# A change to a kernel

A Trainium2 kernel in Tile for eight cores. Each change is traced through the code before it is run; then its result is given, and at the end why.

## The inputs

From the reference program:

~~~python
kernel_name = 'mk_cond_resid_d1_seqx_r2_e96b3f'
_drawn_inputs = setup_float32
def setup_float32(seed: int=0):
    np.random.seed(seed)
    _w = jnp.asarray
    def _rec_inputs():
        import jax
        import jax.numpy as jnp
        _rk = jax.random.key(0)
        x = -0.0003929 + 0.9999 * jax.random.normal(jax.random.fold_in(_rk, 1), (128, 128, 512), jnp.float32)
        _lenS = 128 - jax.random.randint(jax.random.fold_in(_rk, 7), (128,), 0, max(1, 128 // 4) + 1, jnp.int32)
        _lenS2 = 128 - jax.random.randint(jax.random.fold_in(_rk, 8), (128,), 0, max(1, 128 // 4) + 1, jnp.int32)
        cond_2048 = 0.00782532 + 1.00527 * jax.random.normal(jax.random.fold_in(_rk, 11), (128, 1024), jnp.float32)
        return (x, cond_2048)
    x, cond_2048 = _rec_inputs()
    def _L0_cond_setup():
        import jax, jax.numpy as jnp
        import numpy as np
        B, S, D_MODEL, D_INNER, D_STATE = (4, 2048, 512, 1024, 16)
        key = jax.random.key(0)
        ks = jax.random.split(key, 12)
        inp = {'x': jax.random.normal(ks[0], (B, S, D_MODEL), jnp.float32), 't_emb': jax.random.normal(ks[1], (B, D_INNER), jnp.float32), 'W_in': jax.random.normal(ks[2], (2 * D_INNER, D_MODEL), jnp.float32) * 0.02, 'W_conv': jax.random.normal(ks[3], (D_INNER, 1, 4), jnp.float32) * 0.1, 'b_conv': jnp.zeros((D_INNER,), jnp.float32), 'ln_g': jnp.ones((D_INNER,), jnp.float32), 'ln_b': jnp.zeros((D_INNER,), jnp.float32), 'W_xproj': jax.random.normal(ks[4], (3 * D_STATE, D_INNER), jnp.float32) * 0.02, 'W_dt': jax.random.normal(ks[5], (D_STATE, D_STATE), jnp.float32) * 0.01, 'b_dt': jax.random.uniform(ks[6], (D_STATE,), jnp.float32) * 0.1, 'A_log': jax.random.normal(ks[7], (D_STATE,), jnp.float32) * 0.1, 'D': jnp.ones((D_INNER,), jnp.float32) * 0.1, 'W_out': jax.random.normal(ks[8], (D_MODEL, D_INNER), jnp.float32) * 0.02}
        return inp
    _L0_cond_all = _L0_cond_setup()
    _L0_cond_in = {k: v for k, v in _L0_cond_all.items() if k in ('W_in', 'W_conv', 'b_conv', 'ln_g', 'ln_b', 'W_xproj', 'W_dt', 'b_dt', 'A_log', 'D', 'W_out')}
    del _L0_cond_all
    return {'x': x, 'cond_2048': cond_2048, 'L0_cond_W_in': _L0_cond_in['W_in'], 'L0_cond_W_conv': _L0_cond_in['W_conv'], 'L0_cond_b_conv': _L0_cond_in['b_conv'], 'L0_cond_ln_g': _L0_cond_in['ln_g'], 'L0_cond_ln_b': _L0_cond_in['ln_b'], 'L0_cond_W_xproj': _L0_cond_in['W_xproj'], 'L0_cond_W_dt': _L0_cond_in['W_dt'], 'L0_cond_b_dt': _L0_cond_in['b_dt'], 'L0_cond_A_log': _L0_cond_in['A_log'], 'L0_cond_D': _L0_cond_in['D'], 'L0_cond_W_out': _L0_cond_in['W_out']}
def setup_float32(seed=0):
    import zlib
    import numpy as np
    out = dict(_drawn_inputs(seed))
    spreads = {'L0_cond_b_conv': (0.0, 0.1),
     'L0_cond_ln_g': (1.0, 0.2),
     'L0_cond_ln_b': (0.0, 0.1),
     'L0_cond_D': (0.10000000149011612, 0.6)}
    factors = {'L0_cond_W_dt': 34.564, 'L0_cond_b_dt': 27.367, 'L0_cond_A_log': 8.0}
    for name, (base, spread) in spreads.items():
        noise = np.random.default_rng([zlib.crc32(name.encode()), seed]).standard_normal(out[name].shape)
        drawn = base * np.exp(spread * noise) if base else spread * noise
        out[name] = jnp.asarray(drawn.astype(out[name].dtype))
    for name, factor in factors.items():
        out[name] = (out[name] * factor).astype(out[name].dtype)
    return out
def setup_inputs():
    return {k: jnp.asarray(v).astype(jnp.bfloat16) for k, v in setup_float32(0).items()}
~~~

## The kernel

This version passes the check below.

~~~python
from contextlib import ExitStack
import ml_dtypes
import numpy as np
import concourse.bass as bass
from concourse import mybir
from concourse.dve_ops import TENSOR_ADD_SAT
F32 = mybir.dt.float32
F16 = mybir.dt.float16
BF16 = mybir.dt.bfloat16
ACT = mybir.ActivationFunctionType
ALU = mybir.AluOpType
NB = 16
S = 128
DM = 512
DI = 1024
TB = 16
NK = S // TB
PREFIX = "L0_cond_"
def input_shard_spec():
    eight = ("core_a", "core_b", "hbm")
    return {"x": (eight, None, None), "cond_2048": (eight, None)}
def _constants():
    p = np.arange(128)
    j, tq, b = p // 32, (p // 8) % 4, p % 8
    t = tq * 4 + j
    dp = np.zeros((128, 4, 128), np.float16)
    for s in range(4):
        dp[(p + 32 * s) % 128, s, p] = 1
    pi = np.zeros((128, 128), np.float32)
    pi[p, t * 8 + b] = 1
    m48 = np.zeros((128, 48), np.float32)
    m48[:32, :32] = np.eye(32)
    rep = np.zeros((128, 128), np.float32)
    rep[p[:16], :] = (np.arange(128)[None, :] % 16 == np.arange(16)[:, None])
    first = [("idb", np.eye(128)), ("piT", pi.T)]
    half = [
        ("dp", dp.reshape(128, 512)),
        ("mtok", b[:, None] == np.arange(8)),
        ("rt", t[:, None] == np.arange(16)),
        ("mbd", (p // 16)[:, None] == np.arange(8)),
        ("mt4", tq[:, None] == np.arange(4)),
        ("m32", (p % 32)[:, None] == np.arange(32)),
    ]
    brain = [
        ("pi", pi),
        ("m48", m48),
        ("rep", rep),
    ]
    return first, half, brain
def kernel(tc, ins, outs):
    nc = tc.nc
    ctx = ExitStack()
    with ctx:
        _body(ctx, tc, nc, ins, outs)
def _body(ctx, tc, nc, ins, outs):
    x, cond = ins["x"], ins["cond_2048"]
    W = {k[len(PREFIX):]: v for k, v in ins.items() if k.startswith(PREFIX)}
    out = outs[0]
    cst = ctx.enter_context(tc.sbuf_pool(name="cst", bufs=1))
    wrk = ctx.enter_context(tc.sbuf_pool(name="wrk", bufs=2))
    hp = ctx.enter_context(tc.sbuf_pool(name="hp", bufs=16))
    pu = ctx.enter_context(tc.psum_pool(name="pu", bufs=3))
    pb = ctx.enter_context(tc.psum_pool(name="pb", bufs=2))
    C = {}
    parts3 = _constants()
    def load_const(i, nm, dt, npdt, eng):
        arr = np.concatenate([np.asarray(v, np.float32) for _, v in parts3[i]], axis=1).astype(npdt)
        t_ = cst.tile(list(arr.shape), dt, name="k_" + nm)
        eng.dma_start(out=t_[:], in_=nc.inline_tensor(arr, name="c_" + nm)[:])
        o = 0
        for n, v in parts3[i]:
            C[n] = t_[:, o:o + v.shape[1]]
            o += v.shape[1]
    early = [True]
    flip = [0]
    def bank(dtype=F32):
        n = 512 if dtype == F32 else 1024
        if early[0]:
            flip[0] += 1
            if flip[0] % 5 > 1:
                return pu.tile([128, 2 * n], dtype, name="u", tag="u")[:, 0:n]
        return pb.tile([128, n], dtype, name="bank", tag="bank")[:, :]
    WT = []
    def fetch_win(r):
        wt = hp.tile([128, 2, DM], BF16, name="wt", tag="h0", bufs=16)
        nc.sync.dma_start(out=wt[:], in_=W["W_in"][r * 128:(r + 2) * 128, :].rearrange("(a p) d -> p a d", p=128))
        WT.append((r, wt))
    ones = hp.tile([128, 128], F16, name="ones", tag="h1", bufs=16)
    nc.vector.memset(ones[:], 1.0)
    gb = cst.tile([128, DI], BF16, name="gb")
    nc.vector.memset(gb[:], 0.0)
    half = cst.tile([128, 2], F32, name="half")
    nc.vector.memset(half[:], 0.5)
    warm = cst.tile([128, 2], F32, name="warm")
    load_const(0, "ci", BF16, ml_dtypes.bfloat16, nc.sync)
    idb = C["idb"]
    wcr = hp.tile([8, 512], BF16, name="wcr", tag="h1", bufs=16)
    nc.scalar.dma_start(out=wcr[:], in_=W["W_conv"][:, :, :].rearrange("(o p) a q -> o (p a q)", p=128))
    load_const(1, "ch", F16, np.float16, nc.gpsimd)
    dp = C["dp"].rearrange("p (s n) -> p s n", s=4)
    fetch_win(0)
    xs = [wrk.tile([128, 2, DM], BF16, name="x", tag="x", bufs=5)]
    xq = x[:, :, :].rearrange("(g b) t d -> b t g d", g=2)
    for b, eng in enumerate((nc.scalar, nc.gpsimd, nc.sync, nc.scalar, nc.gpsimd, nc.sync, nc.scalar, nc.gpsimd)):
        eng.dma_start(out=xs[0][b::8, :, :], in_=xq[b, 0:TB])
    fetch_win(2)
    cnd = hp.tile([16, DI], BF16, name="cnd", tag="h1", bufs=16)
    nc.gpsimd.dma_start(out=cnd[:], in_=cond[:, :])
    vrow = hp.tile([24, 128], BF16, name="vrow", tag="h1", bufs=16)
    for i, n in enumerate(("ln_g", "ln_b", "b_conv")):
        nc.scalar.dma_start(out=vrow[8 * i:8 * i + 8, :], in_=W[n][:].rearrange("(o p) -> o p", p=128))
    nc.scalar.activation(warm[:], half[:], ACT.Silu)
    fetch_win(4)
    fetch_win(6)
    load_const(2, "cb", BF16, ml_dtypes.bfloat16, nc.sync)
    wx = hp.tile([48, DI], BF16, name="wx", tag="h1", bufs=16)
    nc.sync.dma_start(out=wx[:], in_=W["W_xproj"][:, :])
    nc.sync.dma_start(out=C["m48"][32:48, 32:48], in_=W["W_dt"][:, :].rearrange("a b -> b a"), allow_slow_non_contiguous=True)
    small = cst.tile([16, 2], BF16, name="small")
    nc.sync.dma_start(out=small[:, 0:1], in_=W["b_dt"][:].unsqueeze(1), allow_slow_non_contiguous=True)
    nc.sync.dma_start(out=small[:, 1:2], in_=W["A_log"][:].unsqueeze(1), allow_slow_non_contiguous=True)
    nc.gpsimd.dma_start(out=gb[16:17, :], in_=W["ln_g"][:].unsqueeze(0))
    nc.gpsimd.dma_start(out=gb[17:18, :], in_=W["ln_b"][:].unsqueeze(0))
    winT = cst.tile([128, 4, 2 * DI], BF16, name="winT")
    woutT = cst.tile([128, 8, DM], BF16, name="woutT")
    dbc = cst.tile([128, DI], BF16, name="dbc")
    nc.gpsimd.dma_start(out=dbc[:], in_=W["D"][:].partition_broadcast(128))
    xdr = [nc.dram_tensor(f"xrel{k}", [2, 128, DM], BF16) for k in range(NK)]
    def relay_x(k):
        if k < NK:
            for g in range(2):
                nc.sync.dma_start(out=xdr[k][g].rearrange("(t b) d -> b t d", b=8), in_=x[g * 8:g * 8 + 8, k * TB:(k + 1) * TB, :])
    def load_x(k):
        t_ = wrk.tile([128, 2, DM], BF16, name="x", tag="x", bufs=5)
        nc.sync.dma_start(out=t_[:], in_=xdr[k][:, :, :].rearrange("g p d -> p g d"))
        xs.append(t_)
    relay_x(1)
    wp = cst.tile([128, 8, 49], F16, name="wp")
    nc.vector.memset(wp[:], 1.0)
    zero16 = cst.tile([128, 16], F32, name="zero16")
    nc.vector.memset(zero16[:], 0.0)
    minus1 = cst.tile([128, 2, 16], F32, name="minus1")
    nc.vector.memset(minus1[:], -1.0)
    xr = cst.tile([128, 8, 2, 19, 8], F16, name="xr")
    nc.gpsimd.memset(xr[:, :, :, 0:3, :].rearrange("p c g t b -> p (c g) (t b)"), 0.0)
    NW = 2
    WYs, MSs = [], []
    for i in range(NW):
        ms = cst.tile([128, 2, 128], F16, name=f"ms{i}")
        nc.gpsimd.memset(ms[:], 0.0)
        MSs.append(ms)
        wy = cst.tile([128, 2, 16, 32], F16, name=f"wy{i}")
        nc.gpsimd.memset(wy[:], 0.0)
        WYs.append(wy)
    hzero = hp.tile([128, DI], F16, name="h", tag="h1", bufs=16)
    nc.gpsimd.memset(hzero[:], 0.0)
    cvec = cst.tile([128, 56], F32, name="cvec")
    lng, lnb, bcv = cvec[:, 0:8], cvec[:, 8:16], cvec[:, 16:24]
    teT = cst.tile([128, 8, 2, 8], F32, name="teT")
    diagw = cst.tile([128, 8, 4, 128], F16, name="diagw")
    dg = cst.tile([128, 8, 128], F16, name="dg")
    mt4 = cst.tile([128, 4], F32, name="mt4")
    wraw = cst.tile([128, 8, 48], F16, name="wraw")
    srow = cst.tile([128, 2, 48], F32, name="srow")
    bda = cst.tile([128, 2], F32, name="bda")
    bB = hp.tile([128, 8, 128], F16, name="bB", tag="h1", bufs=16)
    def turn_win():
        r, wt = WT.pop(0)
        pt = bank(BF16)
        for a in range(2):
            for kd in range(4):
                nc.tensor.transpose(pt[:, (kd * 2 + a) * 128:(kd * 2 + a + 1) * 128], wt[:, a, kd * 128:(kd + 1) * 128], idb)
        if early[0] and r % 4:
            nc.vector.tensor_copy(out=winT[:, :, r * 128:(r + 2) * 128], in_=pt.rearrange("p (k c) -> p k c", k=4))
        else:
            nc.scalar.copy(out=winT[:, :, r * 128:(r + 2) * 128], in_=pt.rearrange("p (k c) -> p k c", k=4))
    def warm_up():
        ps = bank()
        for _ in range(9):
            nc.tensor.matmul(ps, lhsT=ones[:], rhs=ones[:].unsqueeze(1).to_broadcast([128, 4, 128]), start=True, stop=True)
    def taps():
        pt = bank(BF16)
        for q in range(4):
            nc.tensor.transpose(pt[:, 8 * q:8 * q + 8], wcr[:].rearrange("o (p q) -> o q p", q=4)[:, q, :], idb[0:8, 0:8])
        nc.vector.tensor_copy(out=cvec[:, 24:56], in_=pt[:, 0:32])
    def diagonals(c):
        for q in range(4):
            nc.vector.tensor_scalar(out=diagw[:, c, q, :], in0=dp[:, 0, :], scalar1=cvec[:, 24 + q * 8 + c:25 + q * 8 + c], scalar2=None, op0=ALU.mult)
    def embedding():
        pt = bank(BF16)
        for c in range(8):
            nc.tensor.transpose(pt[:, 16 * c:16 * c + 16], cnd[:, c * 128:(c + 1) * 128], idb[0:16, 0:16])
        nc.vector.tensor_copy(out=teT[:].rearrange("p c g b -> p (c g b)"), in_=pt[:, 0:128])
    def vectors():
        pt = bank(BF16)
        nc.tensor.transpose(pt[:, 0:24], vrow[:], idb[0:24, 0:24])
        nc.vector.tensor_copy(out=cvec[:, 0:24], in_=pt[:, 0:24])
        nc.vector.tensor_copy(out=mt4[:], in_=C["mt4"])
        nc.gpsimd.tensor_copy(out=bB[:], in_=lnb.unsqueeze(2).to_broadcast([128, 8, 128]))
        for c in range(8):
            nc.gpsimd.tensor_tensor(out=dg[:, c, :], in0=dp[:, 0, :], in1=lng[:, c:c + 1].to_broadcast([128, 128]), op=ALU.mult)
    def project_weights():
        wps = bank()
        for c in range(8):
            nc.tensor.matmul(wps[:, c * 48:(c + 1) * 48], lhsT=wx[:, c * 128:(c + 1) * 128], rhs=C["m48"][0:48, :], start=True, stop=True)
        nc.vector.tensor_copy(out=wraw[:], in_=wps[:, 0:384].rearrange("p (c m) -> p c m", c=8))
        nc.vector.tensor_tensor(out=wp[:, :, 0:48], in0=wraw[:], in1=lng.unsqueeze(2).to_broadcast([128, 8, 48]), op=ALU.mult)
    def more_weights():
        srp = bank()
        for c in range(8):
            nc.tensor.matmul(srp[:, 0:48], lhsT=ones[:], rhs=wp[:, c, 0:48], start=(c == 0), stop=(c == 7))
        for c in range(8):
            nc.tensor.matmul(srp[:, 64:112], lhsT=bB[:, c, :], rhs=wraw[:, c, :], start=(c == 0), stop=(c == 7))
        nc.vector.tensor_copy(out=srow[:], in_=srp[:, 0:128].rearrange("p (a m) -> p a m", a=2)[:, :, 0:48])
        bap = bank()
        nc.tensor.matmul(bap[:, 0:2], lhsT=C["rep"][0:16, :], rhs=small[:], start=True, stop=True)
        nc.vector.tensor_copy(out=bda[:, 0:1], in_=bap[:, 0:1])
        nc.scalar.activation(bda[:, 1:2], bap[:, 1:2], ACT.Tanh)
        nc.vector.tensor_scalar(out=bda[:, 1:2], in0=bda[:, 1:2], scalar1=-0.01, scalar2=None, op0=ALU.mult)
    def piece(pe, act=0.0, pool=0.0, need=None, mark=None):
        return pe, act, pool, need, mark
    def late_weights():
        for r in range(8, 16, 2):
            fetch_win(r)
        wts = []
        for r in range(4):
            wt = hp.tile([128, DI], BF16, name="wt", tag="h0", bufs=16)
            nc.sync.dma_start(out=wt[:], in_=W["W_out"][r * 128:(r + 1) * 128, :])
            wts.append(wt)
        for _ in range(4):
            yield piece(0.55, 0.95)
            turn_win()
        for r in range(4):
            yield piece(0.55, 0.95)
            pt = bank(BF16)
            for c in range(8):
                nc.tensor.transpose(pt[:, c * 128:(c + 1) * 128], wts[r][:, c * 128:(c + 1) * 128], idb)
            nc.scalar.copy(out=woutT[:, :, r * 128:(r + 1) * 128], in_=pt.rearrange("p (c m) -> p c m", c=8))
    ST = {}
    def front(k):
        st = ST[k] = {}
        yield piece(0.55, 0.95, need=("x", k), mark=("xT", k))
        if k == 0:
            warm_up()
            turn_win()
            taps()
        pt = bank(BF16)
        for kd in range(4):
            for g in range(2):
                nc.tensor.transpose(pt[:, (kd * 2 + g) * 128:(kd * 2 + g + 1) * 128], xs[k][:, g, kd * 128:(kd + 1) * 128], C["piT"])
        xT = st["xT"] = wrk.tile([128, 4, 2, 128], BF16, name="xT", tag="xT", bufs=4)
        if k == 0:
            nc.vector.tensor_copy(out=xT[:].rearrange("p a b c -> p (a b c)"), in_=pt)
        else:
            nc.scalar.copy(out=xT[:].rearrange("p a b c -> p (a b c)"), in_=pt)
        if k == 0:
            diagonals(0)
            diagonals(1)
            embedding()
        xc = st["xc"] = wrk.tile([128, 8, 2, 224], F16, name="xc", tag="xc", bufs=2)
        def conv(cp):
            ps = bank()
            for a in range(2):
                c = cp * 2 + a
                for g in range(2):
                    for q in range(4):
                        nc.tensor.matmul(ps[:, a * 256 + g * 128:a * 256 + (g + 1) * 128], lhsT=diagw[:, c, q, :],
                                         rhs=xr[:, c, g, q:q + 16, :].rearrange("p (u j) b -> p j u b", j=4), start=(q == 0), stop=(q == 3))
            for a in range(2):
                c = cp * 2 + a
                nc.scalar.activation(xc[:, c, :, 96:224], ps[:, a * 256:(a + 1) * 256].rearrange("p (g n) -> p g n", g=2), ACT.Silu, bias=bcv[:, c:c + 1])
            if k == 0:
                for a in range(2):
                    c = cp * 2 + a
                    nc.gpsimd.tensor_copy(out=xc[:, c, :, 0:96], in_=xc[:, c, :, 128:224])
            elif cp == 3:
                nc.scalar.dma_start(out=xc[:, :, :, 0:96].rearrange("p c g n -> p (c g) n"), in_=xc[:, :, :, 128:224].rearrange("p c g n -> p (c g) n"))
        for cp in range(4):
            if k == 0:
                if cp < 3:
                    turn_win()
                if cp == 1:
                    vectors()
            yield piece(-0.58, need=("xT", k))
            ps = bank()
            for a in range(2):
                c = cp * 2 + a
                o = ps[:, a * 256:(a + 1) * 256]
                for kd in range(4):
                    for g in range(2):
                        nc.tensor.matmul(o[:, g * 128:(g + 1) * 128], lhsT=winT[:, kd, c * 128:(c + 1) * 128], rhs=xT[:, kd, g, :].rearrange("p (j u b) -> p u j b", u=4, j=4), start=(kd == 0 and g == 0 and a == 0), stop=(kd == 3), skip_group_check=True)
                if a == 0:
                    yield piece(0.58, 0.5, 1.1, mark=("xr", k, cp))
            dst = xr[:, cp * 2:cp * 2 + 2, :, 3:19, :].rearrange("p c g t b -> p (c g) t b")
            src = ps.rearrange("p (e t b) -> p e t b", e=4, t=16)
            emb = teT[:, cp * 2:cp * 2 + 2].rearrange("p c g b -> p (c g) b").unsqueeze(2).to_broadcast([128, 4, 16, 8])
            if early[0]:
                nc.vector.tensor_tensor(out=dst, in0=src, in1=emb, op=ALU.add)
                if k == 0 and cp < 3:
                    diagonals(2 * cp + 2)
                    diagonals(2 * cp + 3)
            else:
                nc.scalar.copy(out=dst, in_=src)
                nc.gpsimd.tensor_tensor(out=dst, in0=dst, in1=emb, op=ALU.add)
            if cp:
                yield piece(1.1, 0.75, need=("xr", k, cp - 1))
                conv(cp - 1)
        yield piece(1.1, 0.75, need=("xr", k, 3), mark=("xc", k))
        if k == 0:
            project_weights()
            more_weights()
        conv(3)
        yield piece(1.4, 0.2, 0.45, need=("xc", k), mark=("pr", k))
        ps = bank()
        psv = ps.rearrange("p (g n) -> p g n", g=2)
        for g in range(2):
            for c in range(8):
                for j in range(4):
                    blk = xc[:, c, g, 96 + 32 * j:128 + 32 * j]
                    nc.tensor.matmul(psv[32 * j:32 * j + 32, g, 0:32], lhsT=blk, rhs=blk, start=(c == 0 and g == 0), stop=(c == 7), skip_group_check=True)
            for c in range(8):
                nc.tensor.matmul(psv[:, g, 32:81], lhsT=xc[:, c, g, 96:224], rhs=wp[:, c, :], start=False, stop=(c == 7), skip_group_check=True)
        pr = st["pr"] = wrk.tile([128, 2, 81], F32, name="pr", tag="pr", bufs=1)
        nc.scalar.copy(out=pr[:], in_=psv[:, :, 0:81])
        if k + 1 < NK:
            nc.gpsimd.tensor_copy(out=xr[:, :, :, 0:3, :].rearrange("p c g t b -> p (c g) (t b)"),
                                  in_=xr[:, :, :, 16:19, :].rearrange("p c g t b -> p (c g) (t b)"))
    def back(k):
        st = ST[k]
        xc, pr = st["xc"], st["pr"]
        yield piece(0, 0, 0.3, need=("pr", k), mark=("a0", k))
        fast = early[0]
        ve = nc.vector if fast else nc.gpsimd
        e2 = wrk.tile([128, 2], F32, name="e2", tag="e2")
        junk = wrk.tile([128, 2, 32], F32, name="jd", tag="jd", bufs=1)
        if fast:
            for g in range(2):
                nc.vector.tensor_tensor_reduce(out=junk[:, g, :], in0=pr[:, g, 0:32], in1=C["m32"], scale=1.0 / DI, scalar=0.0, op0=ALU.mult, op1=ALU.add, accum_out=e2[:, g:g + 1])
        else:
            nc.gpsimd.tensor_tensor(out=junk[:], in0=pr[:, :, 0:32], in1=C["m32"].unsqueeze(1).to_broadcast([128, 2, 32]), op=ALU.mult)
        yield piece(0, 0.45, 2.2, need=("a0", k), mark=("b0", k))
        if not fast:
            for g in range(2):
                nc.scalar.activation(junk[:, g, :], junk[:, g, :], ACT.Copy, scale=1.0 / DI, accum_out=e2[:, g:g + 1])
        sv = wrk.tile([128, 4, 2], F32, name="sv", tag="sv")
        ms = MSs[k % NW]
        ve.tensor_scalar(out=sv[:, 0, :], in0=pr[:, :, 80], scalar1=-1.0 / DI, scalar2=1.0, op0=ALU.mult, op1=ALU.mult)
        ve.tensor_tensor(out=sv[:, 3, :], in0=sv[:, 0, :], in1=sv[:, 0, :], op=ALU.mult)
        ve.tensor_tensor(out=sv[:, 3, :], in0=e2[:], in1=sv[:, 3, :], op=ALU.subtract)
        ve.tensor_scalar(out=sv[:, 3, :], in0=sv[:, 3, :], scalar1=0.0, scalar2=1e-5, op0=ALU.max, op1=ALU.add)
        nc.gpsimd.tensor_tensor(out=sv[:, 1, :], in0=sv[:, 3, :], in1=half[:], op=ALU.pow)
        wide = [128, 2, 48]
        q = wrk.tile(wide, F32, name="q", tag="q")
        q2 = wrk.tile(wide, F32, name="q2", tag="q2")
        ve.tensor_tensor(out=q[:], in0=srow[:, 0, :].unsqueeze(1).to_broadcast(wide), in1=sv[:, 0, :].unsqueeze(2).to_broadcast(wide), op=ALU.mult)
        ve.tensor_tensor(out=q[:], in0=q[:], in1=pr[:, :, 32:80], op=ALU.add)
        yield piece(0, 0, 1.8, need=("b0", k), mark=("b1", k))
        if fast:
            nc.vector.reciprocal(out=sv[:, 2, :], in_=sv[:, 1, :])
        else:
            nc.gpsimd.tensor_tensor(out=sv[:, 2, :], in0=sv[:, 1, :], in1=minus1[:, 0, 0:2], op=ALU.pow)
        ve.tensor_copy(out=ms[:, :, 16:19], in_=sv[:, 0:3, :].rearrange("p a g -> p g a"))
        ve.tensor_tensor(out=q2[:], in0=srow[:, 1, :].unsqueeze(1).to_broadcast(wide), in1=sv[:, 1, :].unsqueeze(2).to_broadcast(wide), op=ALU.mult)
        ve.tensor_tensor(out=q[:], in0=q[:], in1=q2[:], op=ALU.add)
        ve.tensor_tensor(out=q[:], in0=q[:], in1=sv[:, 2, :].unsqueeze(2).to_broadcast(wide), op=ALU.mult)
        yield piece(0.5, 0.6, need=("b1", k), mark=("b2", k))
        pm = bank()
        for gh in range(4):
            nc.tensor.matmul(pm[:, gh * 128:(gh + 1) * 128], lhsT=ms[:, gh // 2, :], rhs=dp[:, (4 - gh) % 4, :], start=True, stop=True)
        msT = wrk.tile([128, 512], F16, name="msT", tag="msT", bufs=1)
        nc.scalar.copy(out=msT[:], in_=pm)
        pr2 = bank()
        for gh in range(4):
            nc.tensor.matmul(pr2[:, gh:gh + 1], lhsT=dp[:, (4 - gh) % 4, :], rhs=ms[:, gh // 2, 18:19], start=True, stop=True)
        rs = wrk.tile([128, 4], F32, name="rs", tag="rs")
        nc.scalar.copy(out=rs[:], in_=pr2[:, 0:4])
        yield piece(1.1, 1.15, need=("b2", k))
        xn = st["xn"] = [wrk.tile([128, 2, 512], F16, name=f"xn{g}", tag=f"xn{g}", bufs=2) for g in range(2)]
        n2 = wrk.tile([128, 4], F32, name="n2", tag="n2")
        for gh in range(4):
            g, h = gh // 2, gh % 2
            ps = bank()
            for c4 in range(4):
                c = h * 4 + c4
                nc.tensor.matmul(ps[:, c4 * 128:(c4 + 1) * 128], lhsT=xc[:, c, g, (3 - gh) * 32:(3 - gh) * 32 + 128], rhs=dg[:, c, :], start=(c4 == 0), stop=False, skip_group_check=True)
            nc.tensor.matmul(ps, lhsT=msT[:, gh * 128:(gh + 1) * 128], rhs=gb[:, h * 512:(h + 1) * 512], start=False, stop=True, skip_group_check=True)
            nc.scalar.activation(xn[g][:, h, :], ps, ACT.Copy, scale=rs[:, gh:gh + 1])
            if gh == 1:
                yield piece(1.1, 2.45, need=("b2", k))
        for gh in range(4):
            g, h = gh // 2, gh % 2
            jk = wrk.tile([128, 512], BF16, name="jk", tag="jk", bufs=1)
            if fast and h:
                nc.vector.tensor_tensor_reduce(out=jk[:], in0=xn[g][:, h, :], in1=xn[g][:, h, :], scale=1.0, scalar=0.0, op0=ALU.mult, op1=ALU.add, accum_out=n2[:, gh:gh + 1])
            else:
                nc.scalar.activation(jk[:], xn[g][:, h, :], ACT.Square, accum_out=n2[:, gh:gh + 1])
            if gh == 1:
                yield piece(0, 1.4, mark=("b5", k))
        n2b = wrk.tile([128, 4], BF16, name="n2b", tag="n2b")
        nc.scalar.copy(out=n2b[:], in_=n2[:])
        yield piece(0.15, 0.1, 0.75, need=("b5", k), mark=("b6", k))
        pn = bank()
        for gh in range(4):
            nc.tensor.matmul(pn[:, gh // 2:gh // 2 + 1], lhsT=dp[:, gh, :], rhs=n2b[:, gh:gh + 1], start=(gh % 2 == 0), stop=(gh % 2 == 1))
        sB = wrk.tile([128, 2], F32, name="sB", tag="sB")
        nc.scalar.copy(out=sB[:], in_=pn[:, 0:2])
        nc.gpsimd.tensor_tensor(out=sB[:], in0=sB[:], in1=half[:], op=ALU.pow)
        yield piece(0, 0, 2.1, need=("b6", k), mark=("b7", k))
        ve.tensor_scalar(out=sB[:], in0=sB[:], scalar1=1.0, scalar2=1.0, op0=ALU.min, op1=ALU.mult)
        ve.tensor_tensor(out=q[:, :, 0:16], in0=q[:, :, 0:16], in1=sB[:].unsqueeze(2).to_broadcast([128, 2, 16]), op=ALU.mult)
        L = wrk.tile([128, 2, 3, 128], F16, name="L", tag="L", bufs=1)
        for g in range(2):
            ve.tensor_tensor(out=L[:, g, :, :].rearrange("p s (b d) -> p s b d", b=8),
                                    in0=q[:, g, :].rearrange("p (s d) -> p s d", s=3).unsqueeze(2).to_broadcast([128, 3, 8, 16]),
                                    in1=C["mtok"].unsqueeze(1).unsqueeze(3).to_broadcast([128, 3, 8, 16]), op=ALU.mult)
        yield piece(0.2, 0.6, need=("b7", k), mark=("b8", k))
        sc = bank()
        scp = sc[:, 0:96].rearrange("p (g s t) -> p g s t", g=2, s=3)
        for g in range(2):
            for s_ in range(3):
                nc.tensor.matmul(scp[:, g, s_, :], lhsT=L[:, g, s_, :], rhs=C["rt"], start=True, stop=True)
        av = wrk.tile([128, 2, 16], F32, name="av", tag="av")
        nc.scalar.activation(av[:], scp[:, :, 2, :], ACT.Tanh, bias=bda[:, 0:1])
        scv = wrk.tile([128, 2, 2, 16], F32, name="scv", tag="scv")
        nc.scalar.copy(out=scv[:], in_=scp[:, :, 0:2, :])
        nc.scalar.activation(av[:], av[:], ACT.Copy, scale=bda[:, 1:2], bias=1.0)
        yield piece(0, 0, 2.6, need=("b8", k), mark=("b9", k))
        P = st["P"] = wrk.tile([128, 2, 16], F32, name="P", tag="P")
        for g in range(2):
            init = 1.0 if k == 0 else ST[k - 1]["P"][:, g, 15:16]
            nc.vector.tensor_tensor_scan(out=P[:, g, :], data0=av[:, g, :], data1=zero16[:], initial=init, op0=ALU.mult, op1=ALU.add)
        rP = wrk.tile([128, 2, 16], F32, name="rP", tag="rP")
        nc.vector.reciprocal(out=rP[:], in_=P[:])
        BT = wrk.tile([128, 2, 16], F32, name="BT", tag="BT")
        ve.tensor_tensor(out=BT[:], in0=scv[:, :, 0, :], in1=rP[:], op=ALU.mult)
        Lt = wrk.tile([128, 2, 224], F16, name="Lt", tag="Lt", bufs=1)
        for g in range(2):
            for lo, n, j0 in ((96, 4, 0), (0, 3, 1)):
                ve.tensor_tensor(out=Lt[:, g, lo:lo + 32 * n].rearrange("p (j u b) -> p j u b", j=n, u=4),
                                        in0=BT[:, g, :].rearrange("p (u j) -> p j u", j=4)[:, j0:j0 + n, :].unsqueeze(3).to_broadcast([128, n, 4, 8]),
                                        in1=C["mbd"].unsqueeze(1).unsqueeze(1).to_broadcast([128, n, 4, 8]), op=ALU.mult)
        hl = st["hl"] = wrk.tile([128, 2, 2, 16], F32, name="hl", tag="hl")
        ve.tensor_scalar(out=hl[:, 0], in0=rP[:], scalar1=10.0, scalar2=1.0, op0=ALU.mult, op1=ALU.mult)
        ve.tensor_scalar(out=hl[:, 1], in0=rP[:], scalar1=-10.0, scalar2=1.0, op0=ALU.mult, op1=ALU.mult)
        yield piece(0.5, 1.9, 1.8, need=("b9", k))
        pw = bank()
        for gh in range(4):
            nc.tensor.matmul(pw[:, gh * 128:(gh + 1) * 128], lhsT=Lt[:, gh // 2, (3 - gh) * 32:(3 - gh) * 32 + 128], rhs=dp[:, 0, :], start=True, stop=True)
        WU = st["WU"] = wrk.tile([128, 4, 4, 128], F16, name="WU", tag="WU")
        for u in range(4):
            nc.scalar.activation(WU[:, :, u, :], pw.rearrange("p (a n) -> p a n", a=4), ACT.Copy, scale=mt4[:, u:u + 1])
        st["wy"] = True
        CP = wrk.tile([128, 2, 16], F32, name="CP", tag="CP")
        nc.gpsimd.tensor_tensor(out=CP[:], in0=scv[:, :, 1, :], in1=P[:], op=ALU.mult)
        WY = st["WY"] = WYs[k % NW]
        for g in range(2):
            for u in range(4):
                nc.gpsimd.tensor_tensor(out=WY[:, g, u * 4:u * 4 + 4, u * 8:u * 8 + 8],
                                        in0=CP[:, g, u * 4:u * 4 + 4].unsqueeze(2).to_broadcast([128, 4, 8]),
                                        in1=C["mbd"].unsqueeze(1).to_broadcast([128, 4, 8]), op=ALU.mult)
    def inject(k, t, g):
        st = ST[k]
        u_ = pu.tile([128, DI], F32, name="u", tag="u")
        for h in range(2):
            gh = g * 2 + h
            r = 32 * ((t + gh) % 4)
            nc.tensor.matmul(u_[:, h * 512:(h + 1) * 512], lhsT=st["WU"][r:r + 32, gh, t // 4, :], rhs=st["xn"][g][r:r + 32, h, :], start=True, stop=True)
        return u_
    def burst(k, t):
        return [inject(k, t, g) for g in range(2)]
    def scan(k, t, g, u_):
        st = ST[k]
        hs = st.setdefault("h", {})
        prev = hzero if (k == 0 and t == 0) else (hs[t - 1, g] if t else ST[k - 1]["h"][TB - 1, g])
        hn = hs[t, g] = hp.tile([128, DI], F16, name=f"h{g}", tag=f"h{g}", bufs=16)
        nc.vector.custom_op(TENSOR_ADD_SAT, out=hn[:], in0=prev[:], in1=u_[:], s0=st["hl"][:, 0, g, t:t + 1], s1=st["hl"][:, 1, g, t:t + 1])
    def scan_step(k, t, us):
        for g in range(2):
            scan(k, t, g, us[g])
    def make_xd(k, g, h):
        xd = ST[k].setdefault("xd", {})
        if h == 0:
            xd[g] = wrk.tile([128, 2, 512], F16, name=f"xd{g}", tag=f"xd{g}", bufs=1)
        nc.gpsimd.tensor_tensor(out=xd[g][:, h, :], in0=ST[k]["xn"][g][:, h, :], in1=dbc[:, h * 512:(h + 1) * 512], op=ALU.mult)
    evs = [nc.dram_tensor(f"ev{i}", [8, 128, 2 * DM], BF16) for i in range(NK - 1)]
    ov = out[:, :, :].rearrange("(r g b) (k t) d -> k r g t b d", r=8, g=2, k=NK)
    ovb = out[:, :, :].rearrange("(r g b) (k t) d -> k g b t r d", r=8, g=2, k=NK)
    def y_rows(ps, k, g, h, us, first, fresh=False):
        st = ST[k]
        if first:
            nc.tensor.matmul(ps, lhsT=dp[:, g * 2 + h, :], rhs=st["xd"][g][:, h, :], start=True, stop=False, skip_group_check=True)
        for u in us:
            for j in range(4):
                t = u * 4 + j
                nc.tensor.matmul(ps[32 * j:32 * j + 32, :], lhsT=st["WY"][:, g, t, :], rhs=st["h"][t, g][:, h * 512:(h + 1) * 512], start=(fresh and u == us[0]), stop=(u == us[-1]), skip_group_check=True)
    def first_y(k):
        st = ST[k]
        st["ya"] = []
        for g in range(2):
            for h in range(2):
                yield piece(1.0, 0.5, need=("xd", k, g))
                ps = bank()
                y_rows(ps, k, g, h, (0, 1), True)
                ya = wrk.tile([128, 512], F16, name="ya", tag="ya", bufs=5)
                nc.scalar.copy(out=ya[:], in_=ps)
                st["ya"].append(ya)
    def second_y(k):
        st = ST[k]
        st["yb"] = []
        for g in range(2):
            for h in range(2):
                yield piece(0.72, 0.5, 1.1)
                ps = bank()
                y_rows(ps, k, g, h, (2, 3), False, True)
                y2 = wrk.tile([128, 512], F16, name="y2", tag="y2", bufs=4)
                nc.scalar.copy(out=y2[:], in_=ps)
                ya = st["ya"][g * 2 + h]
                nc.gpsimd.tensor_tensor(out=ya[:], in0=ya[:], in1=y2[:], op=ALU.add)
    def gates(k, mult):
        st = ST[k]
        st["sg"] = []
        for g in range(2):
            sg = wrk.tile([128, 2, 512], BF16, name="sg", tag="sg")
            st["sg"].append(sg)
            for h in range(2):
                yield piece(1.0, 0.5, 1.1 if mult else 0, need=("xT", k), mark=("yb", k, g))
                ps = bank()
                for kd in range(4):
                    nc.tensor.matmul(ps, lhsT=st["xT"][:, kd, g, :], rhs=winT[:, kd, DI + h * 512:DI + (h + 1) * 512], start=(kd == 0), stop=(kd == 3))
                nc.scalar.activation(sg[:, h, :], ps, ACT.Silu)
                if mult:
                    yb = wrk.tile([128, 512], BF16, name="yb", tag="yb", bufs=5)
                    nc.gpsimd.tensor_tensor(out=yb[:], in0=st["ya"][g * 2 + h][:], in1=sg[:, h, :], op=ALU.mult)
                    st["yb"].append(yb)
    def turn_z(k, g):
        st = ST[k]
        pt = bank(BF16)
        for c in range(8):
            nc.tensor.transpose(pt[:, c * 128:(c + 1) * 128], st["yb"][g * 2 + c // 4][:, (c % 4) * 128:(c % 4 + 1) * 128], C["pi"])
        zT = wrk.tile([128, 8, 128], BF16, name="zT", tag="zT")
        st.setdefault("zT", {})[g] = zT
        return pt, zT[:].rearrange("p a b -> p (a b)")
    def project(k, g, ps, cs, residual):
        if residual:
            nc.tensor.matmul(ps, lhsT=idb, rhs=xs[k][:, g, :], start=True, stop=False)
        for c in cs:
            nc.tensor.matmul(ps, lhsT=ST[k]["zT"][g][:, c, :], rhs=woutT[:, c, :], start=(c == 0 and not residual), stop=(c == 7))
    def phase3(k):
        st = ST[k]
        yield from gates(k, True)
        for g in range(2):
            yield piece(0.55, 0.95, need=("yb", k, g), mark=("zT", k, g))
            pt, zf = turn_z(k, g)
            nc.scalar.copy(out=zf, in_=pt)
        st["ot"] = wrk.tile([128, 2, DM], BF16, name="ot", tag="ot")
        for g in range(2):
            yield piece(-1.08, need=("zT", k, g))
            ps = bank()
            project(k, g, ps, range(4), False)
            yield piece(1.08, 0.5, 1.1, mark=("ot", k))
            project(k, g, ps, range(4, 8), False)
            of = wrk.tile([128, DM], F32, name="of", tag="of", bufs=1)
            nc.scalar.copy(out=of[:], in_=ps)
            nc.gpsimd.tensor_tensor(out=st["ot"][:, g, :], in0=of[:], in1=xs[k][:, g, :], op=ALU.add)
    def gather(k):
        yield piece(0, need=("ot", k))
        ot, ev = ST[k]["ot"], evs[k]
        with tc.collective(replica_groups=[list(range(8))], shared_outs=[ev[:, :, :]], sems=1) as cc:
            (recv,) = cc.sems
            cc.remote_dma_broadcast_einops(ev[:, :, :], ot[:].rearrange("p g d -> p (g d)"), remote_sem=recv, repeat="R p f -> S R p f", strict_dest=False)
            cc.wait_inc(recv, 16, acquire=[ev[:, :, :]])
        for r in range(8):
            for g in range(2):
                nc.sync.dma_start(out=ov[k, r, g], in_=ev[r, :, g * DM:(g + 1) * DM].rearrange("(t b) d -> t b d", b=8))
    every = winT[:].rearrange("p a b -> p (a b)").rearrange("p (g r d) -> p g r d", g=2, r=8)
    def drain(*gens):
        gens = list(gens)
        while gens:
            for g_ in list(gens):
                if next(g_, None) is None:
                    gens.remove(g_)
    def chain(*gens):
        for g_ in gens:
            yield from g_
    class Clock:
        def __init__(self):
            self.pe = self.act = self.pool = 0.0
            self.ends = [0.0, 0.0, 0.0]
            self.banks = [0.0, 0.0]
            self.is_open = False
            self.marks = {}
        def start(self, piece, need=True):
            begin = self.pe
            if need and piece[3]:
                begin = max(begin, self.marks.get(piece[3], 0.0))
            return begin if self.is_open or not piece[0] else max(begin, self.banks[0])
        def run(self, piece):
            pe, act, pool, _, mark = piece
            begin = end = self.start(piece)
            if pe:
                self.pe = end = begin + abs(pe)
                self.is_open = pe < 0
            if act:
                self.act = end = max(self.act, end + 0.15) + act
            if pe > 0:
                self.banks = [self.banks[1], end + 0.15]
            if pool:
                self.pool = end = max(self.pool, end + 0.15) + pool
            if mark:
                self.marks[mark] = end + 0.15
        def inject(self, back, cost):
            self.pe = max(self.pe, self.ends[-back] + 0.1) + cost
            return self.pe
        def scan(self, ready, extra=0.0):
            self.ends = self.ends[1:] + [max(self.ends[-1], ready + 0.15) + 1.26 + extra]
    class Streams:
        def __init__(self, clock):
            self.clock = clock
            self.gens, self.open, self.spent = [], None, 0.0
        def add(self, gen, cost, head=0.0, side=False):
            first = next(gen, None)
            if first:
                self.gens.append([gen, head, (1.0 - head) / cost, side, first])
        def __bool__(self):
            return bool(self.gens)
        def step(self, deadline=None, side=True, only_side=False):
            gens = [self.open] if self.open else [e for e in self.gens if (e[3] if only_side else side or not e[3])]
            if not gens:
                return None
            def order(e_):
                wait = self.clock.start(e_[4]) - self.clock.start(e_[4], False) - 0.1
                if e_[4][2] and not e_[3]:
                    wait = max(wait, self.clock.pool - self.clock.pe - 3.0)
                return max(wait, 0.0), not e_[3], e_[1]
            e = min(gens, key=order)
            now = e[4]
            if deadline is not None and self.clock.start(now) + abs(now[0]) > deadline:
                return None
            self.clock.run(now)
            if not e[3]:
                self.spent += abs(now[0])
            e[1] += abs(now[0]) * e[2]
            self.open = e if now[0] < 0 else None
            e[4] = next(e[0], None)
            if e[4] is None:
                self.gens.remove(e)
            return "side" if e[3] and now[0] else True
    E = mybir.EngineType
    with tc.manual_schedule(engines={E.PE, E.DVE, E.Pool, E.Activation}):
        drain(front(0))
        load_x(1)
        relay_x(2)
        chain_ = back(0)
        next(chain_)
        f1 = front(1)
        next(f1)
        fill = {1: 1, 3: 1, 5: 1, 7: 1, 8: 1, 9: 1, 10: 1}
        n = 0
        while True:
            more = next(chain_, None)
            for _ in range(fill.get(n, 0)):
                next_f1 = next(f1, None)
            if more is None:
                break
            n += 1
        early[0] = False
        clock = Clock()
        def resumed(first, gen):
            yield first
            yield from gen
        us = burst(0, 0)
        ready = [clock.inject(1, 0.2), clock.inject(1, 0.2)]
        for k in range(NK - 1):
            streams = Streams(clock)
            if k == 0:
                load_x(2)
                relay_x(3)
                clock.marks["x", 2] = 4.0
            if k == 0:
                streams.add(chain(resumed(next_f1, f1), front(2)), 18.0)
                streams.add(late_weights(), 5.0)
                total = 18.0 + 5.0
            else:
                streams.add(chain(second_y(k - 1), phase3(k - 1), gather(k - 1)), 13.5)
                total = 13.5
                if k + 2 < NK:
                    streams.add(front(k + 2), 12.0)
                    total += 12.0
            total += 4.0
            side = None
            for t in range(TB):
                scan_step(k, t, us)
                for r in ready:
                    clock.scan(r)
                if t == TB // 2 and k + 3 < NK:
                    load_x(k + 3)
                    relay_x(k + 4)
                    clock.marks["x", k + 3] = clock.pe + 4.0
                if t == TB // 2:
                    streams.add(first_y(k), 4.0, 0.4)
                if side is None and ("pr", k + 1) in clock.marks:
                    side = back(k + 1)
                    streams.add(side, 4.0, 0.0, True)
                limit = 2 if k == 0 else 1
                while streams.spent < (t + 1) * total / TB + 2.0:
                    did = streams.step(clock.ends[-1] - 0.55, limit > 0)
                    if did is None:
                        break
                    limit -= did == "side"
                if t in (3, 4, 6, 7):
                    g, h = divmod((3, 4, 6, 7).index(t), 2)
                    make_xd(k, g, h)
                    clock.pool = max(clock.pool, clock.ends[-2]) + 1.1
                    clock.marks["xd", k, g] = clock.pool + 0.15
                if t == TB - 1:
                    while "wy" not in ST[k + 1]:
                        if side is None and ("pr", k + 1) in clock.marks:
                            side = back(k + 1)
                            streams.add(side, 4.0, 0.0, True)
                        did = streams.step(only_side=side is not None)
                        assert did
                us = burst(k + (t + 1) // TB, (t + 1) % TB)
                ready = [clock.inject(3, 0.2), clock.inject(2, 0.2)]
            while streams.step():
                pass
        k = NK - 1
        st = ST[k]
        st["yb"], st["ot"] = {}, wrk.tile([128, 2, DM], BF16, name="ot", tag="ot")
        half_t = TB // 2
        seq = [(t, g) for t in range(half_t) for g in range(2)] + [(t, g) for g in range(2) for t in range(half_t, TB)]
        queue = {seq[0]: us[0], seq[1]: us[1]}
        streams = Streams(clock)
        streams.add(chain(second_y(k - 1), phase3(k - 1), gather(k - 1)), 13.5)
        streams.add(gates(k, False), 4.0, 0.5)
        ys = {}
        cc_stack = ExitStack()
        def multiply(g, h):
            yb = wrk.tile([128, 512], BF16, name="yb", tag="yb", bufs=5)
            nc.vector.tensor_tensor(out=yb[:], in0=ys[g, h], in1=st["sg"][g][:, h, :], op=ALU.mult)
            st["yb"][g * 2 + h] = yb
        def finish_z(g):
            pt, zf = turn_z(k, g)
            nc.scalar.copy(out=zf[:, 0:512], in_=pt[:, 0:512])
            if g:
                nc.vector.tensor_copy(out=zf[:, 512:1024], in_=pt[:, 512:1024])
            else:
                nc.scalar.copy(out=zf[:, 512:1024], in_=pt[:, 512:1024])
        def finish_o(g):
            ps = bank()
            project(k, g, ps, range(8), True)
            nc.scalar.copy(out=st["ot"][:, g, :], in_=ps)
            cc.remote_dma_broadcast_einops(every[:, g], st["ot"][:, g, :], remote_sem=cc.sems[g], repeat="R p f -> S p R f")
        def store(g):
            cc.wait_inc(cc.sems[g], 16, acquire=[every[:, g]])
            for b in range(8):
                (nc.scalar if g and b % 2 else nc.sync).dma_start(out=ovb[k, g, b], in_=every[b::8, g])
        for i, (t, g) in enumerate(seq):
            scan(k, t, g, queue.pop((t, g)))
            clock.scan(ready.pop(0))
            if i + 2 < len(seq):
                queue[seq[i + 2]] = inject(k, *seq[i + 2])
                ready.append(clock.inject(2, 0.3))
            while streams.spent < (i + 1) * 17.5 / 20 + 1.0 and streams.step(clock.ends[-1] + 2.0 - 0.1):
                pass
            if i in (6, 9, 12, 15):
                j = (6, 9, 12, 15).index(i)
                make_xd(k, j // 2, j % 2)
            if i == 22:
                while streams.step():
                    pass
                cc = cc_stack.enter_context(tc.collective(replica_groups=[list(range(8))], shared_outs=[every], sems=2))
            if i in (23, 24):
                h = i - 23
                ys[0, h] = bank()
                y_rows(ys[0, h], k, 0, h, range(4), True)
            if i in (24, 25):
                multiply(0, i - 24)
            if i == 26:
                finish_z(0)
            if i == 28:
                finish_o(0)
            if i == 29:
                acc = pu.tile([128, DI], F32, name="u", tag="u")
                for h in range(2):
                    ys[1, h] = acc[:, h * 512:(h + 1) * 512]
                    y_rows(ys[1, h], k, 1, h, range(3), True)
        for h in range(2):
            y_rows(ys[1, h], k, 1, h, (3,), False)
        for h in range(2):
            multiply(1, h)
        finish_z(1)
        finish_o(1)
        store(0)
        store(1)
        cc_stack.close()
~~~

## The check

Each version is built for the chip and then run in the instruction-level simulator with its race detector on. The run must end, and the outputs must be finite and agree with the reference within bounds. A version can fail by a data race, a semaphore race, a deadlock, NaN or inf, wrong values, a read of memory that it has not written, or a refusal by the build. The simulator fills memory that was never written with NaN and refuses most reads of bytes that still belong to an earlier tile. Tile gives a tile its slot at its first write; tiles of one tag take their slots in the order in which the code first writes them, while other ready work may be reordered; a deadlock over slots is found when the kernel is built. The race detector takes semaphore waits and drains, with what follows from them, as order. Queue order serves between TensorE's matmuls and transposes, except in the row-tile case below; on another engine it does not order a compute instruction's write after an earlier compute instruction's read, whatever the distance. It also counts as data races, when nothing orders them, two engines on one PSUM bank and 32-partition quadrant, reads included; two matmuls from different row tiles of one tiling mode into one bank and quadrant; and two Pool instructions in which different Q7 cores both read or both write the same 16 partitions, the cores being counted from each operand's start partition. A wait on an engine's compute instruction covers its earlier compute instructions. Most reads of SBUF or PSUM bytes last written under another tensor's name are refused, padding included.

## Change 1, to the kernel above

~~~diff
--- before.py
+++ after.py
@@ -630,7 +630,7 @@
             def order(e_):
                 wait = self.clock.start(e_[4]) - self.clock.start(e_[4], False) - 0.1
                 if e_[4][2] and not e_[3]:
-                    wait = max(wait, self.clock.pool - self.clock.pe - 3.0)
+                    wait = max(wait, self.clock.pool - self.clock.pe - 1.2)
                 return max(wait, 0.0), not e_[3], e_[1]
             e = min(gens, key=order)
             now = e[4]
~~~

### Trace

1. The diff has one hunk. In `Streams.order`, the constant in `wait = max(wait, self.clock.pool - self.clock.pe - 3.0)` becomes 1.2. It touches no buffer, semaphore or shape directly. It only reorders which generator's piece is emitted next.

2. Which pieces are affected? The test is `e_[4][2] and not e_[3]`: non-side pieces with a Pool cost. These are `second_y` (0.72, 0.5, 1.1), the multiplying `gates` (1.0, 0.5, 1.1), the `xr` pieces (0.58, 0.5, 1.1) and `pr` in `front`, and the tail of `phase3`. The second half of a projection is forced through `self.open`. Everything the streams emit is under `tc.manual_schedule`, so emission order fixes the queue order of the engines it lists: PE, DVE, Pool and Activation.

3. How large is the modelled lead after one such piece? `Clock.run` gives PE end e, ACT end e+0.15+0.5, Pool end e+0.65+0.15+1.1, so pool - pe = 1.9. With 3.0 this yields no wait. With 1.2 it yields 0.7, and a stream with wait 0 wins regardless of head.

4. k=0: do the `h0` slots suffer? `late_weights` pieces have no Pool cost and are never penalised. Only the `pr` pieces move later, which lets weight turning go sooner. That closes the place.

5. `pr` has `bufs=1`: could pr(k+2) be emitted before `back(k+1)` has read pr(k+1)? The first side pieces have PE cost 0, so they return True and do not use `limit`. `front(k+2)` has about 9.6 of PE work before its `pr`. No fault appears here.

6. `ya` has `bufs=5`: can `first_y(k)` overtake `gates(k-1)`? Its second piece needs the slot of ya[0] of k-1, freed by the first gate multiply. Spend by the end of t=7 may reach 16.75, of which `front` holds at most about 11. That leaves 5.75 for the A stream, beyond 2.88 + 1.0. The margin depends on deadlines and is not certain, but it looks adequate.

7. Last iteration, k=7: two streams share tag `sg`, declared `wrk.tile([128, 2, 512], BF16, name="sg", tag="sg")` in a pool with `bufs=2`. Stream A is `second_y(6), phase3(6), gather(6)`, head 0, cost 13.5. Stream G is `gates(k, False)`, head 0.5, with no Pool cost. G's two `sg` tiles are released only by `multiply`, emitted from i=24 for g=0 and after the loop for g=1. Does A still get its `sg` tiles first?

8. Before the change: successive A pieces add 1.1 to pool and 0.72 or 1.0 to pe, and injects add 0.3 to pe. From 1.9 the lead stays below 3.0 given no large initial backlog. A's head reaches 0.5 only after 6.75 spent, and after three gates it is 5.88/13.5 = 0.436, so the fourth also goes first. All four A gates precede G's first piece.

9. After the change, taking pool no later than pe at the start and pe = 0.4 after the first inject, with ends[-1] = 1.26:
 - i=0, budget 1.875, deadline 3.16. A1 runs: pe 1.12, pool 3.02. A's wait is 0.7, so G1 runs: pe 2.12. Lead 0.9, so A2 runs: pe 2.84, pool 4.74, spent 2.44.
 - i=1, budget 2.75. pe 3.14, lead 1.6, so G2 runs, ending at 4.14 against deadline 4.42; spent 3.44.
 - i=2, budget 3.625. pe 4.44, lead 0.3, so A3 runs: pe 5.16, pool 7.06, spent 4.16.
 - i=3, budget 4.5. pe 5.46, lead 1.6, so G3 runs, ending at 6.46 against deadline 6.94.

10. G1 writes `sg` for g=0 and G3 writes `sg` for g=1. Both slots are then held for k=7. A has emitted only three `second_y` pieces and no gate. A larger initial Pool backlog would defer A even more.

11. Can A's first `nc.scalar.activation(sg[:, h, :], ps, ACT.Silu)` still get a slot? It needs `multiply(0, ·)` finished. That DVE instruction reads `ys[0, h] = bank()`, filled by PE after all A pieces, since i=22 drains the streams. The `pb` banks ahead of it are emptied by ACT copies queued behind the blocked Silu; the Trainium skill's PSUM page states ScalarE's queue is strict FIFO. ACT waits on DVE, DVE on PE, PE on ACT: a cycle.

12. Ranking: no operand, race or unwritten read is added. The `sg` inversion in the final iteration is deterministic in the emitted order, subject to the unsummed starting backlog. The forecast is a slot deadlock found at build.

Verdict before the run: it deadlocks (chance of passing: 7 in 100).

### Result

The version deadlocked.

~~~text
concourse.bass_interp.DeadlockException: Deadlock detected!
Tile x_2755 (needed by I-2756, InstDMACopy from kernel.py::135) is waiting for a slot of tag 'x' (without tag= or offset=, a tile's tag is its name) of pool 'wrk' (bufs=5); all of that tag's slots are held by x_124, x_1258, x_1994, x_588, x_808.
Tile h1_1992 (needed by I-1993, InstCustomDveAnt from kernel.py::476) is waiting for a slot of tag 'h1' (without tag= or offset=, a tile's tag is its name) of pool 'hp' (bufs=16); all of that tag's slots are held by h1_1256, h1_1296, h1_1335, h1_1388, h1_1417, h1_1447, h1_1500, h1_1549, h1_1683, h1_1693, h1_1736, h1_1778, h1_1840, h1_1879, h1_1923, h1_1935.
Tile u_2067 (needed by I-2068, InstMatmult from kernel.py::467) is waiting for a slot of tag 'u' (without tag= or offset=, a tile's tag is its name) of pool 'pu' (bufs=3); all of that tag's slots are held by u_1987, u_2027, u_2030.
If the tiles on a line above must be live at the same time, raise bufs= for their tag or give some of them another tag.
Core 0, ins I-2034, InstCustomDveAnt from kernel.py::476 deadlocked waiting for instruction I-1993, InstCustomDveAnt from kernel.py::476 to start in instruction I-2034
Core 0, ins I-2036, InstCustomDveAnt from kernel.py::476 deadlocked waiting for instruction I-1993, InstCustomDveAnt from kernel.py::476 to complete in instruction I-2036
Core 0, ins I-2069, InstMatmult from kernel.py::467 deadlocked waiting for instruction I-2068, InstMatmult from kernel.py::467 to start in instruction I-2069
Core 0, ins I-2071, InstMatmult from kernel.py::467 deadlocked waiting for instruction I-2069, InstMatmult from kernel.py::467 to start in instruction I-2071
Core 0, ins I-2074, InstCustomDveAnt from kernel.py::476 deadlocked waiting for instruction I-2069, InstMatmult from kernel.py::467 to complete in instruction I-2074
Core 0, ins I-2074, InstCustomDveAnt from kernel.py::476 deadlocked waiting for instruc
~~~

## Why change 1 failed

Another version passed the same check. Against the failing version (the hunks that bear on the fault; 2 others are left out):

~~~diff
--- before.py
+++ after.py
@@ -509,7 +509,7 @@
         st["yb"] = []
         for g in range(2):
             for h in range(2):
-                yield piece(0.72, 0.5, 1.1)
+                yield piece(0.72, 0.5, 1.1, mark=("second", k, g, h))
                 ps = bank()
                 y_rows(ps, k, g, h, (2, 3), False, True)
                 y2 = wrk.tile([128, 512], F16, name="y2", tag="y2", bufs=4)
@@ -623,14 +623,16 @@
                 self.gens.append([gen, head, (1.0 - head) / cost, side, first])
         def __bool__(self):
             return bool(self.gens)
-        def step(self, deadline=None, side=True, only_side=False):
+        def step(self, deadline=None, side=True, only_side=False, only=None):
             gens = [self.open] if self.open else [e for e in self.gens if (e[3] if only_side else side or not e[3])]
+            if only in gens:
+                gens = [only]
             if not gens:
                 return None
             def order(e_):
                 wait = self.clock.start(e_[4]) - self.clock.start(e_[4], False) - 0.1
                 if e_[4][2] and not e_[3]:
-                    wait = max(wait, self.clock.pool - self.clock.pe - 1.2)
+                    wait = max(wait, self.clock.pool - self.clock.pe - 2.0)
                 return max(wait, 0.0), not e_[3], e_[1]
             e = min(gens, key=order)
             now = e[4]
@@ -682,7 +684,8 @@
                 total = 18.0 + 5.0
             else:
                 streams.add(chain(second_y(k - 1), phase3(k - 1), gather(k - 1)), 13.5)
-                total = 13.5
+                main = streams.gens[0]
+                total = 14.5
                 if k + 2 < NK:
                     streams.add(front(k + 2), 12.0)
                     total += 12.0
@@ -701,12 +704,15 @@
                 if side is None and ("pr", k + 1) in clock.marks:
                     side = back(k + 1)
                     streams.add(side, 4.0, 0.0, True)
-                limit = 2 if k == 0 else 1
+                limit = 2
                 while streams.spent < (t + 1) * total / TB + 2.0:
                     did = streams.step(clock.ends[-1] - 0.55, limit > 0)
                     if did is None:
                         break
                     limit -= did == "side"
+                if t == 7 and k:
+                    while ("second", k - 1, 1, 1) not in clock.marks:
+                        assert streams.step(only=main)
                 if t in (3, 4, 6, 7):
                     g, h = divmod((3, 4, 6, 7).index(t), 2)
                     make_xd(k, g, h)
~~~

The message fits iteration k=1. `x_1258` and `x_1994` directly follow `h1_1256` and `h1_1992`, as `load_x(k + 3)` follows the scans at t=8 for k=0 and k=1. `x_1994` is the fifth `x` tile, the one of `load_x(4)` at k=1, so I-1993 is scan (1, 8, 1). The sixteen `h1` holders are then eight states of k=0 (t=8 to 15) and eight of k=1 (t=0 to 7).

The first eight stay live until `second_y(0)` reads them in `y_rows(ps, k, g, h, (2, 3), False, True)`. Those pieces cost Pool 1.1, so `- 1.2` turns their modelled lead of 1.9 into a wait of 0.7, and `front(3)` is chosen instead. The last g=1 piece was thus still unemitted when the injects for t=10 were queued.

`manual_schedule` fixes the order of each engine it lists, PE and DVE among them. I-2068 (`u_2067`) waits for a `u` slot; `u_1987`, likely the operand of I-1993, is freed only by that scan. I-1993 waits for PE work queued behind I-2068. `x_2755` likely waits downstream, since `phase3(0)` still reads `xs[0]`.

The deciding rule, slots held until the last reader, comes from the code and message. In the passing kernel, 3.0 kept these pieces early. The repair cures it: the mark and the t=7 loop `assert streams.step(only=main)` emit all four pieces before the injects for t=8.

On a chip. The build stops while the instructions are being ordered, so no program exists and nothing reaches a chip.

The trace in hindsight. The outcome was reached by a wrong cause: steps 7 to 11 blame `sg` at k=7, while the reported cycle is over `h1` and `u` in k=1. No step follows tag `h1`; step 4 asks only about `h0`.

Step 6 is false: "That leaves 5.75 for the A stream". 16.75 is only the bound of the loop, not a spend that it must reach, because `if did is None: break` can stop it short at every t. The message shows that not all four pieces (2.88) were emitted before I-1993.

Step 9's sums recount correctly, but its start state is assumed. From that start, 2.0 also puts G1 before A's gates (lead 4.12 - 1.84 = 2.28), but G1 takes only one of the two `sg` slots and A's gates can still use the other, so the pass with 2.0 does not settle whether that start occurs. Whether the `sg` inversion exists at 1.2 is not run to a finding; the message lists no `sg`.

To carry over. When a change alters a priority rule that emits work under a fixed schedule, check for every ring of slots in every iteration that, in each engine's queue, the last readers of the old tiles and the work they depend on are emitted before the instruction that reuses the slot and before queue entries waiting on it. A budget that a deadline can cut short does not guarantee this.
